# A change to a kernel

A Trainium2 kernel in raw Bass. Each change is traced through the code before it is run; then its result is given, and at the end why.

## The inputs

From the reference program:

~~~python
kernel_name = 'mk_hybrid_d1_jaxref_r4_0a2a10'
~~~

The reference program's inputs, by name, type and shape:

~~~text
L0_attn_a_x: float32 [4, 1024, 256]
L0_attn_a_W_in: float32 [3, 256, 256]
L0_attn_a_b_in: float32 [3, 256]
L0_attn_a_params_log: float32 [3, 256]
L0_attn_a_W_mid: float32 [2, 256, 256]
L0_attn_a_b_mid: float32 [2, 256]
L0_attn_a_w1_w: float32 [256, 256]
L0_attn_a_w1_b: float32 [256]
L0_attn_a_w2_w: float32 [256, 256]
L0_attn_a_w2_b: float32 [256]
L0_attn_a_ln_g: float32 [256]
L0_attn_a_ln_b: float32 [256]
L0_attn_b_Wq: float32 [512, 256]
L0_attn_b_Wkv_down: float32 [64, 256]
L0_attn_b_Wk_up: float32 [512, 64]
L0_attn_b_Wv_up: float32 [512, 64]
L0_attn_b_Wo: float32 [256, 512]
L0_ffn_weight: float32 [256, 256]
L0_ffn_bias: float32 [256]
L0_ffn_so_conv_w: float32 [64, 4]
L0_ffn_so_conv_b: float32 [64]
L0_ffn_so_gamma: float32 [64]
L0_ffn_so_beta: float32 [64]
L0_ffn_so_lin_w: float32 [256, 64]
L0_ffn_so_lin_b: float32 [256]
L0_ffn_si_conv_w: float32 [64, 4]
L0_ffn_si_conv_b: float32 [64]
L0_ffn_si_gamma: float32 [64]
L0_ffn_si_beta: float32 [64]
L0_ffn_si_lin_w: float32 [256, 64]
L0_ffn_si_lin_b: float32 [256]
~~~

## The kernel

This version passes the check below. Parts that the changes do not touch are left out, as marked.

~~~python
import math
from contextlib import ExitStack
import concourse.bass as bass
from concourse import mybir
F32 = mybir.dt.float32
F16 = mybir.dt.float16
BF16 = mybir.dt.bfloat16
ALU = mybir.AluOpType
ACT = mybir.ActivationFunctionType
X = mybir.AxisListType.X
P = 128
ROWS = 4096
D = 256
# ... lines 14 to 16 left out
TPC = CH // P
NT = ROWS // P
BATCH = 4
TIME = ROWS // BATCH
NH = 8
HD = 64
TOPK = 32
ROUNDS = TOPK // 8
EPS = 1e-5
PI = 3.141592653589793
ROUND_MAGIC = 1.5 * 2.0 ** 23
TWO_PI_HI = 6.28125
TWO_PI_LO = 2.0 * PI - TWO_PI_HI
TAKEN = -3.0e38
M_UNIT = 64.0
SM_SCALE = HD ** -0.5
P_SHIFT = 8 * math.log(2.0) / SM_SCALE
RING = TIME // P
GROUP = 4
GROUPS = NH // 2
# ... lines 37 to 42 stand in the diff
                        so_conv_w, so_conv_b, so_gamma, so_beta, so_lin_w, so_lin_b,
                        si_conv_w, si_conv_b, si_gamma, si_beta, si_lin_w, si_lin_b, out):
    ctx = ExitStack()
    with ctx:
        def sb(name, shape, dt=F32):
            return ctx.enter_context(nc.sbuf_tensor(name, shape, dt))
        def sem(name):
            return ctx.enter_context(nc.semaphore(name))
        x_rows = x_in.rearrange("b (n p) c -> p (b n) c", p=P)
        out_rows = out.rearrange("b (n p) c -> p (b n) c", p=P)
        x = sb("x", [P, NT, D])
        rs = sb("rs", [P, NT, 2])
        ident = sb("ident", [P, P])
        ident16 = sb("ident16", [P, P], F16)
        minus_ident16 = sb("minus_ident16", [P, P], F16)
        q_store = nc.dram_tensor("q_store", [2, AHEAD, NH, HD, TIME], F16)
# ... lines 59 to 93 left out
        def carve(shape, dt=F32, parts=P):
            n = 1
            for s in shape:
                n *= s
            words = n if dt == F32 else (n + 1) // 2
            a = arena[0:parts, room[0]:room[0] + words]
            room[0] += words
            assert room[0] <= ARENA, room[0]
            if dt != F32:
                a = a.bitcast(dt)
            if len(shape) == 2:
                a = a.rearrange("p (a b) -> p a b", a=shape[0])
            if len(shape) == 3:
                a = a.rearrange("p (a b c) -> p a b c", a=shape[0], b=shape[1])
            return a
# ... lines 109 to 128 left out
        front_at = room[0]
        turned = [[carve([KB2, CH]) for _ in range(2)] for _ in range(2)]
        pa, pb = carve([KB2, CH]), carve([KB2, CH])
        ta, tb = carve([KB2, CH]), carve([KB2, CH])
        v = [carve([KB2, CH]) for _ in range(2)]
        g = v
        after_setup = room[0]
        h = [[carve([KB2, CH]) for _ in range(2)] for _ in range(2)]
        outT, outT2, y1T = carve([KB2, CH]), carve([KB2, CH]), carve([KB2, CH])
        yhat = carve([TPC, D])
        yst6, ymv = carve([TPC, 6]), carve([TPC, 2])
        yve, yrs = carve([TPC]), carve([TPC])
        room[0] = 0
        z_rows = (zrow, carve([TPC, D]))
        front_row = (zrow, arena[:, front_at:front_at + TPC * D].rearrange("p (a b) -> p a b", a=TPC))
# ... lines 144 to 150 stand in the diff
        ex = [carve([2, D]) for _ in range(2)]
        exr = [carve([2, D]) for _ in range(2)]
        sm = [carve([2]) for _ in range(2)]
        rinv = [carve([2]) for _ in range(2)]
        dd = [carve([2, D]) for _ in range(2)]
        sx = [carve([D]) for _ in range(2)]
        sxT = [carve([KB2, P]) for _ in range(2)]
        xb = [carve([D]) for _ in range(2)]
        fs = [carve([D]) for _ in range(2)]
        gs = [carve([D]) for _ in range(2)]
        ob = [carve([D]) for _ in range(2)]
        obx = [carve([D]) for _ in range(2)]
        after_ffn = room[0]
        room[0] = after_rows
        pr = carve([RING, CH])
        pr_hi = [carve([TIME // P, CH], F16) for _ in range(2)]
        pr_lo = [carve([TIME // P, CH], F16) for _ in range(2)]
# ... lines 168 to 172 left out
        kB = [carve([TIME], F16) for _ in range(2)]
        kA = [carve([TIME], F16) for _ in range(2)]
        lat = [carve([TIME // P, 1 + 2 * HD], F16) for _ in range(2)]
        mx = [carve([TPC]) for _ in range(2)]
        mx_half = [carve([TPC, 2]) for _ in range(2)]
        mx_row = [carve([TPC], F16) for _ in range(2)]
# ... lines 179 to 182 left out
        oT = [carve([NH // 2, P]) for _ in range(2)]
# ... lines 184 to 201 left out
        ps = [psum[:, i, :] for i in range(8)]
# ... lines 203 to 224 left out
        s_z = sem("s_z")
        s_zh = sem("s_z_half_chunk_pool")
        s_tps = sem("s_zT_psum")
# ... lines 228 to 230 left out
        n_p = sem("n_next_rstd")
# ... lines 232 to 311 left out
        LN_FFN1, LN_ATTN, LN_FFN2 = NCH, 2 * NCH, 3 * NCH
        ITEMS = NH * 2
        KT = TIME // P
        MX = TPC
        L_STEPS = 10
        ALL = BATCH * ITEMS
        FINALS = TIME // P
        QUERY_AT = {(0, 0): (1, 0), (1, 0): (1, 1), (4, 0): (2, 0), (5, 0): (2, 1), (7, 0): (3, 0), (8, 0): (3, 1),
                    (12, 0): (4, 0), (13, 0): (4, 1)}
        OUT_TURN_AT = {(1, 1): 0, (2, 1): 1, (3, 1): 2, (4, 1): 3, (6, 1): 4, (7, 1): 5, (13, 1): 6, (15, 1): 7}
        OUT_FINAL_AT = {(2, 0): 0, (3, 0): 1, (5, 1): 2, (6, 0): 3, (9, 0): 4, (10, 0): 5, (14, 1): 6, (0, 1): 7}
        TURN_AT = {(8, 1): (0, 0), (9, 1): (0, 1), (10, 1): (1, 0), (11, 1): (1, 1)}
        KEYS_AT = {(11, 0): 0, (12, 1): 1}
        LATENT_AT = {(14, 0): 0, (15, 0): 1}
        ROWS_AT = {(2, 4): 0, (2, 5): 1, (3, 4): 2, (3, 5): 3, (6, 4): 4, (6, 5): 5, (9, 4): 6, (9, 5): 7}
        BESIDE = (4, 3)
# ... lines 328 to 335 stand in the diff
            11: (("query", 0, 0, 7), ("latent", 0, None, 3)),
            12: (("query", 0, 1, 7),),
            13: (("query", 0, 2, 7),),
            14: (("query", 0, 3, 7), ("turn", 1, 0, 2), ("turn", 1, 1, 3)),
            15: (("keys", 1, None, 7),),
            16: (("query", 1, 0, 7), ("latent", 1, None, 3)),
            17: (("query", 1, 1, 7),),
            18: (("query", 1, 2, 7),),
            19: (("query", 1, 3, 7), ("turn", 2, 0, 2), ("turn", 2, 1, 3)),
            20: (("keys", 2, None, 7),),
            21: (("query", 2, 0, 7),),
            22: (("query", 2, 1, 7), ("latent", 2, None, 3)),
            23: (("query", 2, 2, 7),),
            24: (("query", 2, 3, 7), ("turn", 3, 0, 2), ("turn", 3, 1, 3)),
            25: (("keys", 3, None, 7),),
            26: (("query", 3, 0, 7), ("latent", 3, None, 3)),
# ... lines 352 to 355 left out
        group_of = {("ffn", 0): NCH, ("ffn", 1): NCH + 1}
        for B in range(BATCH + 1):
            for what in ((("ffn", 2 * B + 2),) if B + 1 < BATCH else ()) + (
                    (("out", 2 * B - 3),) if B > 1 else ()) + (
                    (("ffn", 2 * B + 3),) if B + 1 < BATCH else ()) + (
                    (("out", 2 * B - 2),) if B else ()) + (
                    (("out", 2 * B - 1),) if B == BATCH else ()):
                group_of[what] = NCH + len(group_of)
# ... lines 364 to 368 left out
        def over_chunks(engine, step):
            for n in range(NCH):
                step(n, n % 2, behind=n > 0, ahead1=n + 1 < NCH, ahead2=n + 2 < NCH, ahead4=n + 4 < NCH)
# ... lines 372 to 436 left out
        def _(sp):
            for dst, src in small:
                sp.dma_start(dst, src, allow_slow_non_contiguous=True).then_inc(s_w1, 16)
# ... lines 440 to 443 left out
            for dst, src in matrices:
                sp.dma_start(dst, src).then_inc(s_w2, 16)
            sp.wait_ge(s_x, 16)
            sp.dma_start(x[:, TPC:2 * TPC, :], x_rows[:, TPC:2 * TPC, :]).then_inc(s_x, 16)
            for dst, src in large:
                sp.dma_start(dst, src, allow_slow_non_contiguous=True).then_inc(s_w, 16)
# ... lines 450 to 492 left out
        def _(pool):
# ... lines 494 to 506 left out
            nc.gpsimd.tensor_scalar(minus_ident16[:, :], ident16[:, :], -1.0, 0.0, ALU.mult, ALU.add).then_inc(s_const, 1)
            for name, s in with_credit.items():
                pool.sem_inc(s, CREDIT[name])
            def rstd(n, of):
                pool.wait_ge(ln_c, n * 8 + 8)
                pool.sem_inc(s_turn, 1)
                nc.gpsimd.tensor_scalar(var_eps[:, :], mv[:, :, 1], EPS, 1.0, ALU.add, ALU.mult).then_inc(ln_p, 1)
                nc.gpsimd.tensor_scalar(neg_mean[:, :], mv[:, :, 0], -1.0, 0.0, ALU.mult, ALU.add).then_inc(ln_p, 1)
                pool.wait_ge(ln_p, n * 4 + 2)
                nc.gpsimd.tensor_tensor(rs[:, bass.ds(of * TPC, TPC), 0], var_eps[:, :],
                                        minus_half[:, 0:TPC], ALU.pow).then_inc(ln_p, 1)
                pool.wait_ge(ln_p, n * 4 + 3)
                nc.gpsimd.tensor_tensor(rs[:, bass.ds(of * TPC, TPC), 1], neg_mean[:, :],
                                        rs[:, bass.ds(of * TPC, TPC), 0], ALU.mult).then_inc(ln_p, 1)
            def turned_back(n, part):
                pool.wait_ge(l_dve, n * L_STEPS + 4)
                nc.gpsimd.tensor_tensor((pa, pb)[part], g[0], (cosT, sinT)[part], ALU.mult).then_inc(l_pool, 1)
            def turned_whole(n):
                pool.wait_ge(l_dve, n * L_STEPS + L_STEPS)
            def add_ln_bias(n):
                pool.wait_ge(s_z, n + 1)
                rows = x[:, bass.ds(n * TPC, TPC), :]
                nc.gpsimd.tensor_tensor(rows, rows, lnb.unsqueeze(1).to_broadcast([P, TPC, D]),
                                        ALU.add).then_inc(l_xb, 1)
            def rstd2(n):
# ... lines 532 to 534 left out
                nc.gpsimd.tensor_scalar(yve, ymv[:, :, 1], EPS, 1.0, ALU.add, ALU.mult).then_inc(l_r2, 1)
                pool.wait_ge(l_r2, n * 2 + 1)
                nc.gpsimd.tensor_tensor(yrs, yve, minus_half[:, 0:TPC], ALU.pow).then_inc(l_r2, 1)
            def residual(n):
# ... lines 539 to 541 left out
                nc.gpsimd.tensor_tensor(rows, rows, yhat, ALU.add).then_inc(l_x, 1)
            def next_rstd(t, group, n, part=(0, 1, 2)):
                g4 = group * 4
                tiles = bass.ds(t, n)
                if 0 in part:
                    pool.wait_ge(n_d, group + 1)
                    if not (isinstance(group, int) and group == 0):
                        pool.wait_ge(n_p, g4)
                    pool.sem_inc(s_turn, 1)
                    nc.gpsimd.tensor_tensor(nve[:, 0:n], nmv[:, tiles, 1], eps_c[:, 0:n], ALU.add).then_inc(n_p, 1)
                    nc.gpsimd.tensor_tensor(nnm[:, 0:n], nmv[:, tiles, 0], minus_one[:, 0:n],
                                            ALU.mult).then_inc(n_p, 1)
                if 1 in part:
                    pool.wait_ge(n_p, g4 + 2)
                    nc.gpsimd.tensor_tensor(rs[:, tiles, 0], nve[:, 0:n], minus_half[:, 0:n], ALU.pow).then_inc(n_p, 1)
                if 2 in part:
                    pool.wait_ge(n_p, g4 + 3)
                    nc.gpsimd.tensor_tensor(rs[:, tiles, 1], nnm[:, 0:n], rs[:, tiles, 0], ALU.mult).then_inc(n_p, 1)
            rstd(0, 0)
# ... lines 561 to 563 left out
            nc.gpsimd.tensor_tensor(scaled, scaled, gam.unsqueeze(1).to_broadcast([P, 2 * KB2, D]),
                                    ALU.mult).then_inc(s_scaled, 1)
# ... lines 566 to 568 left out
            for k in range(KB2):
                nc.gpsimd.tensor_scalar(decT[:, k, :], decT[:, k, :], decay[:, k:k + 1], 0.0,
                                        ALU.add, ALU.add).then_inc(s_decay, 1)
            rstd(1, 1)
# ... lines 573 to 578 left out
            turned_back(0, 0)
            turned_back(0, 1)
            rstd(2, 2)
            turned_whole(0)
            add_ln_bias(0)
            def lru_step(n, c, behind, ahead1, ahead2, ahead4):
                if ahead1:
                    turned_back(n + 1, 0)
                if behind:
                    rstd2(n - 1)
                if ahead1:
                    turned_back(n + 1, 1)
                    turned_whole(n + 1)
                if behind:
                    residual(n - 1)
# ... lines 594 to 603 stand in the diff
                pool.wait_ge(s_tps, turns)
                for j in (2, 3):
                    last = nc.gpsimd.tensor_scalar(dst[:, j, :], x[:, of * TPC + j, :], rs[:, of * TPC + j, 0:1],
                                                   rs[:, of * TPC + j, 1:2], ALU.mult, ALU.add)
                last.then_inc(s_zh, 1)
            over_chunks(pool, lru_step)
            rstd2(NCH - 1)
            residual(NCH - 1)
            pool.wait_ge(n_p, 4 * (NCH - 1))
            half_rows(NCH - 2, front_row[0], 2 * (LN_FFN1 + NCH - 3))
            def bn(f):
                pool.wait_ge(f_bst, (NCH + 1) * (f + 1))
                nc.gpsimd.tensor_scalar(bn_var[:, :], bmv[:, 1:2], EPS, 1.0, ALU.add, ALU.mult).then_inc(f_bn, 1)
                pool.wait_ge(f_bn, 5 * f + 1)
                nc.gpsimd.tensor_tensor(bn_tmp[:, :], bn_var[:, :], minus_half[:, 0:1], ALU.pow).then_inc(f_bn, 1)
                pool.wait_ge(f_bn, 5 * f + 2)
                nc.gpsimd.tensor_tensor(bn_scale[:, :], bn_tmp[:, :], bnp[:, 1:2], ALU.mult).then_inc(f_bn, 1)
                pool.wait_ge(f_bn, 5 * f + 3)
                nc.gpsimd.tensor_tensor(bn_var[:, :], bmv[:, 0:1], bn_scale[:, :], ALU.mult).then_inc(f_bn, 1)
                pool.wait_ge(f_bn, 5 * f + 4)
                nc.gpsimd.tensor_tensor(bn_bias[:, :], bnp[:, 2:3], bn_var[:, :], ALU.subtract).then_inc(f_bn, 1)
            def tail(f, t, p):
# ... lines 626 to 628 left out
                nc.gpsimd.tensor_tensor(dd[p][:, 1, :], ex[p][:, 1, :], exr[p][:, 1, :],
# ... lines 630 to 632 left out
                nc.gpsimd.tensor_tensor(sx[p], dd[p][:, 1, :], zf[t % Z_RING], ALU.mult).then_inc(f_s, 1)
                pool.wait_ge(f_er, T * 2 + 2 + CREDIT["f_er"])
                nc.gpsimd.tensor_tensor(dd[p][:, 0, :], ex[p][:, 0, :], exr[p][:, 0, :],
                                        ALU.subtract).then_inc(f_d, 1)
                nc.gpsimd.tensor_tensor(xb[p].unsqueeze(1), x[:, bass.ds(t, 1), :],
                                        fbias[:, :].unsqueeze(1), ALU.add).then_inc(f_xb, 1)
                pool.wait_ge(f_d, T * 2 + 2)
                pool.wait_ge(f_fs, T + 1 + CREDIT["f_fs"])
                nc.gpsimd.tensor_tensor(ob[p], fs[p], dd[p][:, 0, :], ALU.mult).then_inc(f_ob, 1)
                pool.wait_ge(f_ob, T + 1)
                pool.wait_ge(f_xb, T + 1)
                nc.gpsimd.tensor_tensor(obx[p], ob[p], xb[p], ALU.add).then_inc(f_obx, 1)
# ... lines 645 to 647 left out
                nc.gpsimd.tensor_tensor(x[:, bass.ds(t, 1), :], gs[p].unsqueeze(1), obx[p].unsqueeze(1),
                                        ALU.add).then_inc(f_x, 1)
            def rstd_of(kind, chunk):
                next_rstd(chunk * TPC, group_of[kind, chunk], TPC)
            def duplicate(G, c):
                cs = slice(c * CH, c * CH + CH)
                for odd in range(2):
                    slot, src = (2 * G + odd) % Q_RING, HD * odd
                    pool.wait_ge(a_q, query_no(G, c) * 2 + odd + 1)
                    nc.gpsimd.tensor_scalar(qA[HD - src:P - src, slot, cs], qA[src:src + HD, slot, cs], 1.0, 0.0,
                                            ALU.mult, ALU.add).then_inc(a_dup, 1)
                pool.wait_ge(a_dup, query_no(G, c) * 2 + 2)
            def ffn(f):
                bn(f)
                if f == 0:
                    for m, (rows, value) in enumerate((
                            (lat[0][:, :, 0:1], 1.0), (lat[1][:, :, 0:1], 1.0), (qB_words[HD:P, :], 0.0), (kB_words[HD:P, :], 0.0),
                            (kB[0][HD:HD + 1, :], M_UNIT), (kB[1][HD:HD + 1, :], M_UNIT))):
                        pool.wait_ge(s_prep, 4 + m)
                        nc.gpsimd.memset(rows, value).then_inc(s_prep, 1)
                    pool.wait_ge(s_prep, 4 + CLEARED)
                for t in range(NT):
# ... lines 670 to 675 stand in the diff
            ffn(0)
            def low(W, kt):
                c = W % 2
                pool.wait_ge(a_hi, W * KT + kt + 1)
                nc.gpsimd.tensor_tensor(pr_lo[c][:, kt, :], pr[:, kt, :], pr_hi[c][:, kt, :],
                                        ALU.subtract).then_inc(a_lP, 1)
            for W in range(ALL):
                B, w = W // ITEMS, W % ITEMS
                wait_from(pool, a_ops, W - 1)
                for kt in LOW_POOL:
                    low(W, kt)
                    if kt in (3, 7):
                        what, n, part = beside(W, kt // 7)
                        if what == "query":
                            pool.wait_ge(a_lP, low_done(W, kt))
                            duplicate(n, part)
                if w in STATS_AT and AHEAD <= B + 1 < BATCH:
                    rstd_of("ffn", 2 * B + 2 + STATS_AT[w])
# ... lines 694 to 697 left out
            for n in range(NCH):
# ... lines 699 to 703 left out
                pool.wait_ge(n_p, 4 * group_of["out", n] + 4)
                half_rows(n, z_rows[n % 2], 2 * (LN_FFN2 + n - 1) if n > 1 else 2 * LN_FFN2)
            ffn(1)
        @block.scalar
        def _(act):
            act.wait_ge(s_w1, N_W1)
            nc.scalar.activation(expd, prm[:, P_LOG:P_LOG + 6], ACT.Exp).then_inc(s_act0, 1)
            act.wait_ge(s_act0, 1)
            nc.scalar.activation(decay, expd[:, 0:2], ACT.Exp, scale=-1.0).then_inc(s_act0, 1)
            act.wait_ge(s_gam, 16)
            nc.scalar.activation(gam, gam, ACT.Exp).then_inc(s_gam, 1)
            act.wait_ge(s_ang, 1)
            nc.scalar.activation(trig, ang_n, ACT.Sin).then_inc(s_act0, 1)
            def z_rows_of(of, dst, rows=TPC):
                act.sem_inc(s_turn, 1)
                for j in range(rows):
                    t = of * TPC + j
                    last = nc.scalar.activation(dst[:, j:j + 1, :], x[:, bass.ds(t, 1), :], ACT.Identity,
                                                bias=rs[:, bass.ds(t, 1), 1], scale=rs[:, bass.ds(t, 1), 0])
                last.then_inc(s_z, 1)
            def zT_chunk(n, c, banks):
                for k in range(KB2):
                    act.wait_ge(s_tps, n * 2 + k + 1)
                    nc.scalar.activation(zT[c][:, k, :], ps[banks + k][:, :], ACT.Copy).then_inc(s_zT, 1)
            def lru_z(n, c):
                act.wait_ge(ln_p, n * 4 + 4)
                if not (isinstance(n, int) and n == 0):
                    act.wait_ge(s_tps, n * 2)
# ... lines 732 to 744 left out
            def put(n, dsts, cols):
                act.wait_ge(s_pe0, n + 1)
                src = ps[4 + n % 2][:, 0:cols]
                if len(dsts[0].shape) == 3:
                    src = src.rearrange("p (h d) -> p h d", d=HD)
                for dst in dsts:
                    last = nc.scalar.activation(dst, src, ACT.Copy)
# ... lines 752 to 768 left out
            def lru_step(n, c, behind, ahead1, ahead2, ahead4):
# ... lines 770 to 776 left out
                for m in range(KB2):
                    act.wait_ge(l_ops, n * 2 + m + 1)
                    nc.scalar.activation(outT[:, m, :], ps[4 + m][:, :], ACT.Identity,
                                         bias=obias[:, m:m + 1]).then_inc(l_o, 1)
                    nc.scalar.activation(outT2[:, m, :], ps[4 + m][:, :], ACT.Identity,
                                         bias=obias2[:, m:m + 1]).then_inc(l_o, 1)
# ... lines 783 to 786 left out
                for m in range(KB2):
                    act.wait_ge(l_y1ps, n * 2 + m + 1)
                    nc.scalar.activation(y1T[:, m, :], ps[6 + m][:, :], ACT.Gelu,
                                         bias=prm[:, W1B + m:W1B + m + 1]).then_inc(l_y1, 1)
                if n >= NCH - 2:
                    front_rows(2 * (n - NCH + 2) + 1)
            def front_rows(m):
                act.wait_ge(n_p, 4 * m + 4)
                act.wait_ge(s_tps, 2 * (LN_FFN1 + m - 1) if m > 1 else 2 * LN_FFN1)
# ... lines 796 to 804 left out
            for m in range(5, NCH):
                zT_chunk(LN_FFN1 + m, m % 2, 2 * (m % 2))
                if m + 1 < NCH:
                    front_rows(m + 1)
            def z_tile(t, dst):
                return nc.scalar.activation(dst.unsqueeze(1), x[:, bass.ds(t, 1), :], ACT.Identity,
                                            bias=rs[:, bass.ds(t, 1), 1], scale=rs[:, bass.ds(t, 1), 0])
            def ffn_z(f, t):
                T = t + f * NT
                wait_from(act, f_s, T - Z_RING + 1)
                z_tile(t, zf[t % Z_RING]).then_inc(f_z, 1)
            def ffn_zT(f, t, p):
                T = t + f * NT
                act.wait_ge(f_tps, T + 1)
                nc.scalar.activation(zfT[p], ps[0][:, 0:D].rearrange("p (k c) -> p k c", k=KB2),
                                     ACT.Copy).then_inc(f_zT, 1)
# ... lines 821 to 827 stand in the diff
                if not (isinstance(T, int) and T < 2):
                    act.wait_ge(f_d, T * 2 - 2)
                    act.wait_ge(f_ri, T - 1)
                for i in range(2):
                    act.wait_ge(f_k[i], T * 8 + 1)
# ... lines 833 to 839 stand in the diff
                for i in (1, 0):
                    act.wait_ge(f_k[i], T * 8 + 8)
                    nc.scalar.activation(exr[p][:, i, :], wk[p][:, i, 1, :], ACT.Exp,
                                         bias=nm[p][:, i:i + 1]).then_inc(f_er, 1)
            def ffn_gs(f, t, p):
                T = t + f * NT
                act.wait_ge(f_gps, T + 1)
                nc.scalar.activation(gs[p], ps[6][:, 0:D], ACT.Copy, scale=rinv[p][:, 1:2]).then_inc(f_gs, 1)
            def ffn_fs(f, t, p):
                T = t + f * NT
                act.wait_ge(f_ri, T + 1)
                act.wait_ge(f_fps, T + 1)
                nc.scalar.activation(fs[p], ps[5][:, 0:D], ACT.Copy, scale=rinv[p][:, 0:1]).then_inc(f_fs, 1)
            def ffn_sT(f, t, p):
                T = t + f * NT
                act.wait_ge(f_sps, T + 1)
                nc.scalar.activation(sxT[p], ps[4][:, 0:D].rearrange("p (k c) -> p k c", k=KB2),
                                     ACT.Copy).then_inc(f_sT, 1)
            def gelu(at, cols):
                return nc.scalar.activation(xcT[:, at:at + cols], xcT[:, at:at + cols], ACT.Gelu,
                                            bias=bn_bias[:, 0:1], scale=bn_scale[:, 0:1])
            def ffn(f):
                base = LN_FFN2 if f else LN_FFN1
                if f:
                    ready = [4 * group_of["out", n] + 4 for n in range(NCH)]
                    act.wait_ge(n_p, ready[1])
                    for c in range(2):
                        z_rows_of(c, z_rows[c], 2)
                    zT_chunk(base, 0, 0)
                    for n in range(NCH - 2):
                        c = n % 2
                        act.wait_ge(n_p, ready[n + 2])
                        z_rows_of(n + 2, z_rows[c], 2)
                        zT_chunk(n + (base + 1), 1 - c, 2 * (1 - c))
                    zT_chunk(base + NCH - 1, 1, 2)
                for p in range(2):
                    ffn_z(f, p)
                    ffn_zT(f, p, p)
                act.wait_ge(f_bn, 5 * (f + 1))
                act.wait_ge(f_xc, NCH * (f + 1))
                for t in range(2):
                    gelu(t * P, P).then_inc(f_g01, 1)
# ... lines 882 to 889 stand in the diff
                    ffn_z(f, t + 2)
                    ffn_rest(f, t, q)
                    if f == 0:
                        head_first(t)
                    ffn_zT(f, t + 2, q)
# ... lines 895 to 901 stand in the diff
                ffn_rest(f, NT - 2, 0)
                ffn_exp(f, NT - 1, 1)
                ffn_sT(f, NT - 2, 0)
                ffn_fs(f, NT - 2, 0)
                ffn_gs(f, NT - 2, 0)
                ffn_rest(f, NT - 1, 1)
                ffn_sT(f, NT - 1, 1)
                ffn_fs(f, NT - 1, 1)
                ffn_gs(f, NT - 1, 1)
            def attn_row(B, r):
                c, j = r // TPC, r % TPC
                t = (B * 2 + c) * TPC + j
                if j == 0:
                    act.wait_ge(n_p, 4 * group_of["ffn", B * 2 + c] + 4)
                last = nc.scalar.activation(z_rows[c][:, j, :], x[:, t, :], ACT.Identity,
                                            bias=rs[:, t, 1:2], scale=rs[:, t, 0:1])
                if j == TPC - 1:
                    last.then_inc(s_z, 1)
            def turned(B, c, k, bank):
                n = LN_ATTN + B * 2 + c
                act.wait_ge(s_tps, n * 2 + k + 1)
# ... lines 923 to 942 left out
            def max_scaled(W):
                act.wait_ge(a_mw, W + 1)
                wait_from(act, a_qm, 16 * (W - 1))
                nc.scalar.activation(mx_row[W % 2], mx[W % 2], ACT.Copy, scale=-1.0 / M_UNIT,
                                     bias=P_SHIFT / M_UNIT).then_inc(a_cv, 1)
            def exps(W, kt):
# ... lines 949 to 951 left out
                nc.scalar.activation(pr[:, kt, :], ps[6 + kt % 2][:, :], ACT.Exp, scale=SM_SCALE).then_inc(a_P, 1)
# ... lines 953 to 958 left out
            def head_first(t):
                for what, k, part, bank in HEAD_AT.get(t - 1, ()):
# ... lines 961 to 971 left out
                        n = k * GROUPS + part
                        if k > 1 and part == 0:
                            act.wait_ge(s_qst[k - 2], 2 * GROUPS * 16)
                        act.wait_ge(h_qps, n + 1)
                        nc.scalar.activation(staged[n % (2 * GROUPS)][:, 0, :], ps[bank][:, :],
                                             ACT.Copy).then_inc(h_qhi, 1)
            def head_second(t):
                for what, k, part, bank in HEAD_AT.get(t - 1, ()):
                    B, c = k // 2, k % 2
                    if what == "keys":
                        act.wait_ge(h_kmps, k + 1)
                        nc.scalar.activation(kA[B][HD:P, c * CH:c * CH + CH], ps[bank][HD:P, :],
                                             ACT.Copy).then_inc(a_kl, 1)
                    if what == "query":
                        n = k * GROUPS + part
# ... lines 987 to 994 stand in the diff
            for W in range(ALL):
                B, w = W // ITEMS, W % ITEMS
                for kt in range(KT):
                    exps(W, kt)
                    if kt:
                        high(W, kt - 1)
                    if kt in (2, 3, 6, 7):
                        what, n, part = beside(W, kt // 6)
                        bank = BESIDE[kt // 6]
                        if what == "query":
                            query(n, part, kt % 2 if kt < 6 else kt - 6, bank)
                        if kt in (2, 6):
                            if what == "out_turn":
                                out_turned(n, bank)
                            if what == "turn":
# ... lines 1010 to 1016 left out
                    if (w, kt) in ROWS_AT and AHEAD <= B + 1 < BATCH:
                        attn_row(B + 1, ROWS_AT[w, kt])
# ... lines 1019 to 1021 left out
            ffn(1)
        @block.vector
        def _(dve):
# ... lines 1025 to 1032 left out
            link(nc.vector.tensor_scalar(ang[:, 2:4], expd[:, 2:4], PI / 2, None, ALU.add))
            link(nc.vector.tensor_scalar(ang_n, ang, 1.0 / (2 * PI), ROUND_MAGIC, ALU.mult, ALU.add))
            link(nc.vector.tensor_scalar(ang_n, ang_n, ROUND_MAGIC, None, ALU.subtract))
            link(nc.vector.scalar_tensor_tensor(out=ang, in0=ang_n, scalar=-TWO_PI_HI, in1=ang,
                                                op0=ALU.mult, op1=ALU.add))
            link(nc.vector.scalar_tensor_tensor(out=ang, in0=ang_n, scalar=-TWO_PI_LO, in1=ang,
                                                op0=ALU.mult, op1=ALU.add))
            nc.vector.tensor_scalar(ang_n, ang, -3.1415925, 3.1415925, ALU.max, ALU.min).then_inc(s_ang, 1)
            for q in range(4):
                link(nc.vector.tensor_tensor(gbias[:, q:q + 1], prm[:, B_IN + q:B_IN + q + 1],
                                             expd[:, 4 + q % 2:5 + q % 2], ALU.mult))
            link(nc.vector.tensor_tensor(obias, prm[:, B_IN + 4:B_IN + 6], prm[:, B_MID:B_MID + 2], ALU.add))
            link(nc.vector.tensor_tensor(obias, obias, prm[:, B_MID + 2:B_MID + 4], ALU.subtract))
            link(nc.vector.tensor_tensor(obias2, obias, prm[:, W2B:W2B + 2], ALU.add))
# ... lines 1047 to 1081 left out
            link(nc.vector.tensor_tensor(norm, trig[:, 0:2], trig[:, 0:2], ALU.mult))
            link(nc.vector.tensor_tensor(ang[:, 0:2], trig[:, 2:4], trig[:, 2:4], ALU.mult))
            link(nc.vector.tensor_tensor(norm, norm, ang[:, 0:2], ALU.add))
            link(nc.vector.tensor_scalar(norm, norm, -0.5, 1.5, ALU.mult, ALU.add))
            for k in range(KB2):
                link(nc.vector.tensor_tensor(cosT[:, k, 0:1], trig[:, 2 + k:3 + k], norm[:, k:k + 1], ALU.mult))
                link(nc.vector.tensor_tensor(sinT[:, k, 0:1], trig[:, k:k + 1], norm[:, k:k + 1], ALU.mult))
            m = 1
            while m < CH:
# ... lines 1091 to 1093 left out
                for k in range(KB2):
                    cm, sm_ = cosT[:, k, m - 1:m], sinT[:, k, m - 1:m]
                    c0, s0 = cosT[:, k, 0:m], sinT[:, k, 0:m]
                    nc.vector.tensor_scalar(ta[:, k, 0:m], s0, sm_, None, ALU.mult).then_inc(s_chain, 1)
                    nc.vector.tensor_scalar(tb[:, k, 0:m], c0, sm_, None, ALU.mult).then_inc(s_chain, 1)
                steps[0] += 4
                dve.wait_ge(s_chain, steps[0])
                for k in range(KB2):
                    cm, sm_ = cosT[:, k, m - 1:m], sinT[:, k, m - 1:m]
                    c0, s0 = cosT[:, k, 0:m], sinT[:, k, 0:m]
                    nc.vector.scalar_tensor_tensor(out=cosT[:, k, m:2 * m], in0=c0, scalar=cm, in1=ta[:, k, 0:m],
                                                   op0=ALU.mult, op1=ALU.subtract).then_inc(s_chain, 1)
                    nc.vector.scalar_tensor_tensor(out=sinT[:, k, m:2 * m], in0=s0, scalar=cm, in1=tb[:, k, 0:m],
                                                   op0=ALU.mult, op1=ALU.add).then_inc(s_chain, 1)
# ... lines 1108 to 1111 left out
            def turned_in(n, qs):
                wait_from(dve, l_dve, (n - 1) * L_STEPS + 2)
                for q in qs:
                    e, m = q // 2, q % 2
                    dve.wait_ge(l_ups, n * 4 + q + 1)
                    for part, table in enumerate((cosT, sinT)):
                        nc.vector.scalar_tensor_tensor(out=turned[e][part][:, m, :], in0=ps[u_bank(n, q)][:, :],
                                                       scalar=gbias[:, q:q + 1], in1=table[:, m, :],
                                                       op0=ALU.add, op1=ALU.mult).then_inc(l_u, 1)
            def sums(n):
                dve.wait_ge(l_u, n * 8 + 8)
                wait_from(dve, l_dve, n * L_STEPS)
                nc.vector.tensor_tensor(v[0], turned[0][0], turned[1][1], ALU.add).then_inc(l_dve, 1)
                nc.vector.tensor_tensor(v[1], turned[1][0], turned[0][1], ALU.subtract).then_inc(l_dve, 1)
            def scan(n, c, e):
                base = n * L_STEPS
                dve.wait_ge(l_dve, base + 1 + e)
                for k in range(KB2):
                    first = 0.0 if c == 0 else h[0][e][:, k, CH - 1:CH]
                    nc.vector.tensor_tensor_scan(g[e][:, k, :], decT[:, k, :], v[e][:, k, :], first,
                                                 ALU.mult, ALU.add).then_inc(l_dve, 1)
            def turned_back(n, c):
# ... lines 1134 to 1136 left out
                nc.vector.tensor_tensor(ta, g[1], sinT, ALU.mult).then_inc(l_dve, 1)
                nc.vector.tensor_tensor(tb, g[1], cosT, ALU.mult).then_inc(l_dve, 1)
# ... lines 1139 to 1145 left out
                nc.vector.tensor_tensor(hi, pb, tb, ALU.add).then_inc(l_dve, 1)
# ... lines 1147 to 1156 left out
            def centred(n):
# ... lines 1158 to 1161 left out
                for j in range(TPC):
                    nc.vector.scalar_tensor_tensor(out=yhat[:, j, :],
                                                   in0=ps[6 + j // 2][:, D * (j % 2):D * (j % 2) + D],
                                                   scalar=ymv[:, j, 0:1], in1=lng,
                                                   op0=ALU.subtract, op1=ALU.mult).then_inc(l_yc, 1)
# ... lines 1167 to 1189 left out
            def conv_matrix():
                dve.wait_ge(s_prep, 4)
                for k, i in ((0, 0), (0, 1), (1, 0), (1, 1)):
                    link(nc.vector.tensor_reduce(conv[:, k, i * QUAD:i * QUAD + QUAD],
                                                 cvs[:, k, i, :].rearrange("p (g f) -> p g f", f=4), X, ALU.add))
                dve.sem_inc(s_dve_conv, 1)
            def features(f, n):
                dve.wait_ge(f_xc_ps, f * NCH + n + 1)
                nc.vector.tensor_scalar(xcT[:, n * CH:n * CH + CH], ps[xc_bank(f, n)][:, :], bnp[:, 0:1], None,
                                        ALU.add).then_inc(f_xc, 1)
                dve.wait_ge(f_xc, f * NCH + n + 1)
                nc.vector.bn_stats(bst[:, n:n + 1, :], xcT[:, n * CH:n * CH + CH]).then_inc(f_bst, 1)
            def lru_step(n, c, behind, ahead1, ahead2, ahead4):
# ... lines 1203 to 1219 left out
                if ahead4:
# ... lines 1221 to 1226 left out
                    next_stats((n - 1) * TPC, (n - 1) * TPC, n - 1, TPC)
                if n == 3:
                    conv_matrix()
                if n == 4:
                    bias_row(0, 0)
                    bias_row(32, 0)
                if n == 5:
                    bias_row(64, 1)
                if n >= NCH - 2:
                    features(0, 2 * (n - NCH + 2))
            over_chunks(dve, lru_step)
            stats2(NCH - 1)
            centred(NCH - 1)
            features(0, 3)
            features(0, 4)
# ... lines 1242 to 1254 stand in the diff
            def topk_first(f, t, p):
                T = t + f * NT
                if not (isinstance(T, int) and T < 2):
                    dve.wait_ge(f_er, T * 2 - 2 + CREDIT["f_er"])
                dve.wait_ge(f_lg, T + 1)
                dve.sem_inc(s_turn, 1)
                topk_round(f, t, p, 0)
                topk_round(f, t, p, 1)
            def topk_rest(f, t, p):
                topk_round(f, t, p, 2)
                topk_round(f, t, p, 3)
            def over_sums(f, t, p):
                T = t + f * NT
                if not (isinstance(T, int) and T < 2):
                    dve.wait_ge(f_gs, T - 1 + CREDIT["f_gs"])
# ... lines 1270 to 1272 left out
            def ffn(f):
# ... lines 1274 to 1286 left out
            def stats_of(kind, chunk, part=(0, 1, 2)):
                group = group_of[kind, chunk]
# ... lines 1289 to 1305 left out
            def final(J, bank):
                dve.wait_ge(a_fm, J + 1)
                nc.vector.tensor_tensor(x[:, J, :], x[:, J, :], ps[bank][:, 0:D], ALU.add).then_inc(a_fx, 1)
# ... lines 1309 to 1323 left out
            def normalise(W):
# ... lines 1325 to 1329 left out
                nc.vector.tensor_tensor(o_sb[B % 2][:, c * TPC:c * TPC + TPC, hh * HD:hh * HD + HD],
                                        o[:, :, 1:1 + HD],
                                        rden.unsqueeze(2).to_broadcast([P, TPC, HD]), ALU.mult).then_inc(a_O, 1)
# ... lines 1333 to 1337 left out
            def head(t):
                if t in HEAD_STATS_AT:
                    chunk = HEAD_STATS_AT[t]
                    dve.wait_ge(f_x, chunk * TPC + TPC + CREDIT["f_x"])
                    stats_of("ffn", chunk)
            ffn(0)
# ... lines 1344 to 1347 left out
            for W in range(ALL):
                B, w = W // ITEMS, W % ITEMS
                for kt in range(KT):
# ... lines 1351 to 1354 left out
                    if kt == 5 and w in STATS_AT and AHEAD <= B + 1 < BATCH:
                        chunk = 2 * B + 2 + STATS_AT[w]
                        dve.wait_ge(f_x, chunk * TPC + TPC + CREDIT["f_x"])
                        stats_of("ffn", chunk)
# ... lines 1359 to 1376 left out
            ffn(1)
        @block.tensor
        def _(pe):
            mm = nc.tensor.matmul
            def transposes(n, rows, banks):
                pe.wait_ge(s_z, n + 1)
                for k in range(KB2):
# ... lines 1384 to 1386 left out
                    last.then_inc(s_tps, 1)
# ... lines 1388 to 1413 left out
            def lru_step(n, c, behind, ahead1, ahead2, ahead4):
# ... lines 1415 to 1490 left out
            for a in range(NH // 2):
                o = bank_for(8 + a)
                pe.wait_ge(s_ev0, 5 + a)
                for r in (0, HD):
                    last = mm(o[r:r + HD, 0:D], wv_n[r:r + HD, a, :], woT[r:r + HD, a, :], start=True, stop=True)
                last.then_inc(s_pe0, 1)
            for k in range(KB2):
                for odd in range(2):
                    o = bank_for(12 + 2 * k + odd)
                    for a in range(NH // 2):
                        rows = slice(HD * odd, HD * odd + HD)
                        last = mm(o[:, a * HD:a * HD + HD], wq_n[rows, a, k * P:k * P + P], wk_n[rows, a, :],
                                  start=True, stop=True)
                    last.then_inc(s_pe0, 1)
            lru_u(1, 1, (2, 3))
# ... lines 1506 to 1514 stand in the diff
                if not (isinstance(T, int) and T == 0):
                    pe.wait_ge(f_zT, T + 0)
                z = zf[t % Z_RING]
                for k in range(KB2):
                    last = nc.tensor.transpose(ps[0][:, k * P:k * P + P], z[:, k * P:k * P + P], ident[:, :])
                last.then_inc(f_tps, 1)
            def ffn_logits(f, t, p):
                T = t + f * NT
                if not (isinstance(T, int) and T == 0):
                    pe.wait_ge(f_lg, T + 0)
                mm(ps[1][:, :], bias_ones[:, :], bias_rows[:, :], start=True, stop=False)
                if t < 2:
                    pe.wait_ge(f_g01, 2 * f + t + 1)
                else:
                    pe.wait_ge(f_xa_all, NCH * f + t // TPC + 1)
                mm(ps[1][:, :], xcT[:, t * P:t * P + P], lin[:, :], start=False, stop=True).then_inc(f_lps, 1)
# ... lines 1531 to 1548 left out
            def ffn(f):
                if f == 0:
                    for n in range(4, NCH):
                        front_turn(n)
                        feature_chunk(0, n - 1)
                    feature_chunk(0, NCH - 1)
                else:
                    for n in range(2):
                        pe.wait_ge(s_zh, 3 + n)
                        transposes(LN_FFN2 + n, z_rows[n], 2 * n)
                    for n in range(NCH):
                        feature_chunk(1, n)
                        if n + 2 < NCH:
                            pe.wait_ge(s_zh, 5 + n)
                            transposes(LN_FFN2 + n + 2, z_rows[n % 2], 2 * (n % 2))
                for p in range(2):
                    ffn_z_turned(f, p, p)
                for p in range(2):
                    ffn_logits(f, p, p)
# ... lines 1568 to 1574 stand in the diff
                    if f == 0:
                        head_first(t)
            read = [None, None]
            head_read = {}
            def turn(B, c, k, bank):
                n = LN_ATTN + B * 2 + c
                pe.wait_ge(s_z, n + 1)
                for j in range(TPC):
                    last = nc.tensor.transpose(ps[bank][:, j * P:j * P + P], z_rows[c][:, j, k * P:k * P + P],
                                               ident[:, :])
                last.then_inc(s_tps, 1)
            def keys(B, c, bank, k):
                if k == 0:
                    pe.wait_ge(s_zT, (LN_ATTN + B * 2 + c) * 2 + 2)
                last = mm(ps[bank][:, :], WdT[:, k, :], zT[c][:, k, :], start=k == 0, stop=k == KB2 - 1)
                if k:
                    last.then_inc(a_kps, 1)
            def query(G, c, bank, k):
                if k == 0:
                    pe.wait_ge(s_zT, (LN_ATTN + G // GROUPS * 2 + c) * 2 + 2)
# ... lines 1595 to 1619 left out
            def slot_work(W, slot, half):
# ... lines 1621 to 1639 left out
                if what == "turn" and half == 0:
                    turn(n, part[0], part[1], bank)
                    read[slot] = (s_zT, (LN_ATTN + n * 2 + part[0]) * 2 + part[1] + 1)
# ... lines 1643 to 1683 left out
            def head_first(t):
                for what, k, part, bank in HEAD_AT.get(t, ()):
# ... lines 1686 to 1688 left out
                    if what == "turn":
                        turn(B, c, part, bank)
                        head_read[bank] = (s_zT, (LN_ATTN + k) * 2 + part + 1)
# ... lines 1692 to 1706 left out
            def head_second(t):
                for what, k, part, bank in HEAD_AT.get(t - 1, ()):
# ... lines 1709 to 1725 left out
            ffn(0)
# ... lines 1727 to 1758 left out
            ffn(1)
# ... lines 1760 to 1781 left out
~~~

## The check

Each version is built for the chip and then run in the instruction-level simulator with its race detector on. The run must end, and the outputs must be finite and agree with the reference within bounds. A version can fail by a data race, a semaphore race, a deadlock, NaN or inf, wrong values, a read of memory that it has not written, or a refusal by the build. The simulator fills memory that was never written with NaN and refuses most reads of bytes that still belong to an earlier tile.

## Change 1, to the kernel above

~~~diff
--- before.py
+++ after.py
@@ -37,6 +37,7 @@
 Q_RING = 4
 Z_RING = 4
 AHEAD = 2
+LG_RING = 3
 B_IN, P_LOG, B_MID, W1B, W2B = 0, 6, 12, 16, 18
 def hybrid_block_kernel(nc, x_in, W_in, b_in, params_log, W_mid, b_mid, w1_w, w1_b, w2_w, w2_b,
                         ln_g, ln_b, Wq, Wkv_down, Wk_up, Wv_up, Wo, f_weight, f_bias,
@@ -144,7 +145,7 @@
         after_rows = room[0]
         zf = [carve([D]) for _ in range(Z_RING)]
         zfT = [carve([KB2, P]) for _ in range(2)]
-        lg = [carve([2, D]) for _ in range(2)]
+        lg = [carve([2, D]) for _ in range(LG_RING)]
         wk = [carve([2, 2, D]) for _ in range(2)]
         m8 = [carve([2, ROUNDS, 8]) for _ in range(2)]
         nm = [carve([2]) for _ in range(2)]
@@ -328,8 +329,8 @@
         HALVES = 2 * TPC
         MAX_BANKS = 3
         HEAD_STATS_AT = {6: 0, 10: 1, 14: 2, 18: 3}
-        HEAD_ROWS_AT = {8: (0, 1), 9: (2, 3), 12: (4,), 13: (5,), 14: (6, 7), 16: (8,), 17: (9,), 18: (10,), 19: (11,),
-                        21: (12,), 22: (13,), 23: (14,), 24: (15,)}
+        HEAD_ROWS_AT = {7: (0, 1), 8: (2, 3), 11: (4,), 12: (5,), 13: (6, 7), 15: (8,), 16: (9,), 17: (10,), 18: (11,),
+                        20: (12,), 21: (13,), 22: (14,), 23: (15,)}
         HEAD_AT = {
             9: (("turn", 0, 0, 2), ("turn", 0, 1, 3)),
             10: (("keys", 0, None, 7),),
@@ -594,10 +595,10 @@
                 if n == 0:
                     add_ln_bias(1)
                     rstd(3, 3)
+                if ahead4:
+                    rstd(n + 4, n + 4)
                 if ahead2:
                     add_ln_bias(n + 2)
-                if ahead4:
-                    rstd(n + 4, n + 4)
                 if behind:
                     next_rstd((n - 1) * TPC, n - 1, TPC)
             def half_rows(of, dst, turns):
@@ -670,6 +671,18 @@
                     tail(f, t, t % 2)
                     if f == 0 and t in HEAD_STATS_AT:
                         rstd_of("ffn", HEAD_STATS_AT[t])
+                    if f == 0:
+                        head_rows(t)
+            def head_rows(t):
+                for r in HEAD_ROWS_AT.get(t, ()):
+                    k, j = r // TPC, r % TPC
+                    if j == 0:
+                        pool.wait_ge(n_p, 4 * group_of["ffn", k] + 4)
+                        pool.wait_ge(s_tps, 2 * (LN_ATTN + max(0, k - 1)) if k != 1 else 2 * LN_ATTN)
+                    last = nc.gpsimd.tensor_scalar(z_rows[k % 2][:, j, :], x[:, r, :], rs[:, r, 0:1], rs[:, r, 1:2],
+                                                   ALU.mult, ALU.add)
+                    if j == TPC - 1:
+                        last.then_inc(s_z, 1)
             next_rstd((NCH - 1) * TPC, NCH - 1, TPC)
             pool.wait_ge(n_p, 4 * NCH)
             half_rows(NCH - 1, front_row[1], 2 * (LN_FFN1 + NCH - 2))
@@ -821,7 +834,7 @@
             def ffn_logits(f, t, p):
                 T = t + f * NT
                 act.wait_ge(f_lps, T + 1)
-                nc.scalar.activation(lg[p], ps[1][:, :].rearrange("p (k c) -> p k c", k=2),
+                nc.scalar.activation(lg[t % LG_RING], ps[1][:, :].rearrange("p (k c) -> p k c", k=2),
                                      ACT.Copy).then_inc(f_lg, 1)
             def ffn_exp(f, t, p):
                 T = t + f * NT
@@ -833,7 +846,7 @@
                 nc.scalar.activation(nm[p], m8[p][:, :, 0, 0], ACT.Copy, scale=-1.0).then_inc(f_nm, 1)
                 act.wait_ge(f_nm, T + 1)
                 for i in range(2):
-                    nc.scalar.activation(ex[p][:, i, :], lg[p][:, i, :], ACT.Exp, bias=nm[p][:, i:i + 1],
+                    nc.scalar.activation(ex[p][:, i, :], lg[t % LG_RING][:, i, :], ACT.Exp, bias=nm[p][:, i:i + 1],
                                          accum_out=sm[p][:, i:i + 1]).then_inc(f_e, 1)
             def ffn_rest(f, t, p):
                 T = t + f * NT
@@ -882,8 +895,8 @@
                 gelu(2 * P, CH - 2 * P).then_inc(f_xa_all, 1)
                 for n in range(1, NCH):
                     gelu(n * CH, CH).then_inc(f_xa_all, 1)
-                    if n in (1, 3):
-                        ffn_logits(f, n // 2, n // 2)
+                    if n in (1, 3, 5):
+                        ffn_logits(f, n // 2, 0)
                 ffn_exp(f, 0, 0)
                 for t in range(NT - 2):
                     q = t % 2
@@ -895,7 +908,8 @@
                     ffn_exp(f, t + 1, 1 - q)
                     ffn_sT(f, t, q)
                     ffn_fs(f, t, q)
-                    ffn_logits(f, t + 2, q)
+                    if t + 3 < NT:
+                        ffn_logits(f, t + 3, 1 - q)
                     if f == 0:
                         head_second(t)
                     ffn_gs(f, t, q)
@@ -987,8 +1001,6 @@
                         act.wait_ge(h_qmps, n + 1)
                         nc.scalar.activation(staged[n % (2 * GROUPS)][:, 1, :], ps[bank][:, :],
                                              ACT.Copy).then_inc(h_qlo, 1)
-                for r in HEAD_ROWS_AT.get(t, ()):
-                    attn_row(r // (2 * TPC), r % (2 * TPC))
             ffn(0)
             max_scaled(0)
             act.wait_ge(f_x, NT + CREDIT["f_x"])
@@ -1242,13 +1254,13 @@
             def topk_round(f, t, p, r):
                 T = t + f * NT
                 for i in range(2):
-                    src = lg[p][:, i, :] if r == 0 else wk[p][:, i, (r - 1) % 2, :]
+                    src = lg[t % LG_RING][:, i, :] if r == 0 else wk[p][:, i, (r - 1) % 2, :]
                     if r:
                         dve.wait_ge(f_k[i], T * 8 + 2 * r)
                         dve.sem_inc(s_turn, 1)
                     nc.vector.max(m8[p][:, i, r, :], src).then_inc(f_k[i], 1)
                 for i in range(2):
-                    src = lg[p][:, i, :] if r == 0 else wk[p][:, i, (r - 1) % 2, :]
+                    src = lg[t % LG_RING][:, i, :] if r == 0 else wk[p][:, i, (r - 1) % 2, :]
                     dve.wait_ge(f_k[i], T * 8 + 2 * r + 1)
                     dve.sem_inc(s_turn, 1)
                     nc.vector.match_replace(wk[p][:, i, r % 2, :], m8[p][:, i, r, :], src, TAKEN).then_inc(f_k[i], 1)
@@ -1506,9 +1518,6 @@
             pe.wait_ge(s_ev0, 16)
             pe.wait_ge(s_par, 2)
             over_chunks(pe, lru_step)
-            def ffn_front(f, t, p):
-                ffn_z_turned(f, t, p)
-                ffn_logits(f, t, p)
             def ffn_z_turned(f, t, p):
                 T = t + f * NT
                 pe.wait_ge(f_z, T + 1)
@@ -1568,7 +1577,11 @@
                 for t in range(NT):
                     ffn_full(f, t, t % 2)
                     if t + 2 < NT:
-                        ffn_front(f, t + 2, t % 2)
+                        ffn_z_turned(f, t + 2, t % 2)
+                    if t == 0:
+                        ffn_logits(f, 2, 0)
+                    if t + 3 < NT:
+                        ffn_logits(f, t + 3, 1 - t % 2)
                     if f == 0:
                         head_second(t)
                     ffn_in(f, t, t % 2)
~~~

### Trace

1. Hunks in diff order.
- `LG_RING = 3`: a new constant.
- `lg`: three [2, D] fp32 buffers instead of two, which moves later FFN carves up by 512 words.
- `HEAD_ROWS_AT`: every key one tile earlier.
- Pool `lru_step`: `rstd(n + 4, n + 4)` moves ahead of `add_ln_bias(n + 2)`; touches `ln_c`, `ln_p`, `rs`, `s_z`, `l_xb`.
- Pool `ffn`: new `head_rows`, writing `z_rows`, reading `x` and `rs`, waiting `n_p` and `s_tps`, raising `s_z`.
- Scalar `ffn_logits` and `ffn_exp`: index `lg[t % LG_RING]`.
- Scalar gelu loop: logits at n = 1, 3, 5.
- Scalar tile loop: logits of t + 3.
- Scalar `head_second`: `attn_row` calls removed.
- Vector `topk_round`: `lg[t % LG_RING]`.
- PE: `ffn_front` removed; logits issued for 2 at t == 0, then for t + 3; `ps[1]`, `f_lps`, `f_lg`.

2. Space. From `after_rows`, in words: zf 1024, zfT 512, lg 1536, wk 2048, m8 128, nm 4, ex 1024, exr 1024, sm 4, rinv 4, dd 1024, and seven pairs of 512 (sx, sxT, xb, fs, gs, ob, obx) 3584. The sum is 11916, against 11404 before. The attention overlay from the same start has pr 4096, pr_hi 2 x 2048 and pr_lo 2 x 2048, that is 12288. The FFN region still ends 372 words below the end of `pr_lo`, and that larger overlay already fitted. The growth therefore reaches neither the arena limit nor the head buffers (`lat`, `kA`, `kB`) carved after `pr_lo`. Lines 168 to 172 are left out, but they come after this point.

3. The `rstd`/`add_ln_bias` swap. `rstd(n + 4)` waits `ln_c` at (n + 4) * 8 + 8 and touches no `x`. At n = 0 the order becomes rstd(3), rstd(4), add_ln_bias(2), so `ln_p` still counts chunks in order. The postponed `add_ln_bias(2)` waits `s_z` at 3, raised by Scalar's z rows of chunk 2, which need `ln_p` at 12, already met. The DVE lines that lead to the statistics of chunk n + 4 are left out. No printed wait makes them depend on `l_xb`, so no cycle shows here.

4. `head_rows` on Pool. The operands are SBUF fp32 tiles with two [P, 1] scalars, the same form as `half_rows`; no PSUM is touched. Does each chunk have its rstd in time? Chunk 0 at t = 7 waits `n_p` at 4 * 8 + 4 = 36, which `rstd_of("ffn", 0)` at t = 6 supplies. Chunks 1, 2, 3 start at t = 11, 15, 20, after rstd at 10, 14, 18. The bytes of `x` were finished before DVE's statistics, whose `n_d` Pool waited on.

5. Is a `z_rows` slot overwritten too soon? For k = 0 and k = 1 the wait is `s_tps` at 32, all front turns. For k = 2 it is 34, the two turns of chunk 0 (n = 16). For k = 3 it is 36, those of chunk 1. Slots are k % 2, so each wait covers the last reader of its slot.

6. Can `s_z` be met by two engines' increments? Scalar has given 16 before Pool's `bn(0)` can pass, since the features behind `f_bst` need the transposes that waited on `s_z`. Pool then gives 17 to 20 at t = 8, 13, 18, 23, while PE's turns sit at t = 9, 14, 19, 24. Scalar's next increments follow `act.wait_ge(f_x, NT + CREDIT["f_x"])`, which comes after Pool's tile 31. The counts are ordered.

7. Ring slots of `lg`. Scalar's copy of tile t + 3 reuses the slot of tile t. In loop t it follows `ffn_exp(t + 1)`, which is issued after `ffn_rest(t)` with its waits `f_k[i], T * 8 + 8`, so DVE has finished reading tile t. The Scalar reads of `ex` for tile t precede it too, and `f_er`/`f_s` chains stand behind them. Slots 0, 1, 2 for the first three tiles are distinct. For f = 1 the index uses t, not T, so tile 0 reuses slot 0 after tile 30; all of FFN 0 is finished by then.

8. Now the hand-over of logits at the start of f = 0. Scalar order: `ffn_z(0)`, `ffn_zT(0)`, `ffn_z(1)`, `ffn_zT(1)`, the first gelus, then n = 1 with `ffn_logits(f, 0, 0)`, n = 3 with tile 1, n = 5 with tile 2, the remaining gelus, `ffn_exp(f, 0, 0)`, and only then the loop whose t = 0 trip issues `ffn_z(f, t + 2)`. At n = 5 the wait is `act.wait_ge(f_lps, T + 1)` with T = 2, so `f_lps` >= 3.

9. Who raises `f_lps` to 3? PE order: `ffn_z_turned` 0 and 1, `ffn_logits` 0 and 1 (giving 1 and 2), then t = 0: `ffn_full(f, 0, 0)`, `ffn_z_turned(f, 2, 0)`, and after it `if t == 0: ffn_logits(f, 2, 0)`. The third increment lies behind `ffn_z_turned` of tile 2.

10. What does that call wait for? Its first printed line is `pe.wait_ge(f_z, T + 1)`, here `f_z` >= 3. The printed increments of `f_z` are `z_tile(t, zf[t % Z_RING]).then_inc(f_z, 1)` in `ffn_z`, called for tiles 0 and 1 before the gelus and for tile 2 only in the Scalar loop at t = 0. So `f_z` stands at 2 when Scalar reaches n = 5. Could a credit lift it? Credited waits are written with `+ CREDIT[...]`; this one has no such term.

11. The cycle is closed. Scalar at n = 5 needs `f_lps` 3; PE gives that after passing `f_z` 3; Scalar gives `f_z` 3 after n = 5. In the earlier version Scalar copied tile 2's logits in the loop, behind `ffn_z(2)`, so the same PE order was harmless. Could PE reorder? The Trainium skill's page on TensorE says that MATMULs keep program order and only LDWEIGHTS is pulled ahead; a semaphore wait on the sequencer is not passed. The body of `ffn_full` is left out, but whatever it waits on can only add to the stall.

12. Later trips, briefly. In loop t PE issues logits t + 3 after `ffn_z_turned(t + 2)`, and Scalar copies t + 3 after `ffn_z(t + 2)` and `ffn_zT(t + 2)`; those would agree. PE's `f_lg` >= T guards `ps[1]`. The fault is confined to the preloaded third tile, and f = 0 meets it first.

13. Weighing. Space, the Pool rows, the `s_z` counts and the ring slots close on printed lines. The wait cycle of steps 8 to 11 holds on every schedule and is reached in the first FFN, before any output. The forecast is a deadlock between Scalar at `f_lps` 3 and PE at `f_z` 3.

Verdict before the run: it deadlocks (chance of passing: 3 in 100).

### Result

The version deadlocked.

~~~text
DeadlockException: Deadlock detected!
simulate(): machine quiescent with 9 timeline(s) still parked — deadlock:
  Core 0: ACT waits for PE, PE waits for ACT.
  The program has branches, so an instruction said to be still to come may never run.
  Core 0: ACT is stuck at I-3481 (Activation, kernel.py:837): f_logits_psum (Sem153) is 2 and must be >= 3. PE I-15459 (Matmult, kernel.py:1539) would add 1, but comes 4 instructions after I-15453, where PE is stuck; 61 more instructions would add to it.
  Core 0: PE is stuck at I-15453 (EventSemaphore, just before kernel.py:1528): f_z (Sem149) is 2 and must be >= 3. ACT I-3490 (Activation, kernel.py:823) would add 1, but comes 8 instructions after I-3481, where ACT is stuck; 61 more instructions would add to it.
  Core 0: PL is stuck at I-732 (EventSemaphore, just before kernel.py:630): f_exp (Sem158) is 0 and must be >= 2. ACT I-3488 (Activation, kernel.py:849) would add 1, but comes 6 instructions after I-3481, where ACT is stuck; 127 more instructions would add to it.
  Core 0: SP is stuck at I-122 (DMACopy, kernel.py:460): h_query_low (Sem176) is 0 and must be >= 1. ACT I-3823 (Activation, kernel.py:1002) would add 1, but comes 195 instructions after I-3481, where ACT is stuck; 15 more instructions would add to it.
  Core 0: DVE is stuck at I-9290 (Reciprocal, kernel.py:1284): f_exp (Sem1
~~~

## Trying a fix

Steps 8 to 11 found it: ACT at line 837 holds `f_logits_psum` 2 of 3, PE before line 1528 holds `f_z` 2 of 3. Tile 2's PE logits must precede `ffn_z_turned(f, 2, 0)`; moving them keeps Scalar's early copy.

~~~diff
--- before.py
+++ after.py
@@ -1577,8 +1577,8 @@
                 for t in range(NT):
                     ffn_full(f, t, t % 2)
+                    if t == 0:
+                        ffn_logits(f, 2, 0)
                     if t + 2 < NT:
                         ffn_z_turned(f, t + 2, t % 2)
-                    if t == 0:
-                        ffn_logits(f, 2, 0)
                     if t + 3 < NT:
                         ffn_logits(f, t + 3, 1 - t % 2)
~~~

Tile 2's logits now need only `f_lg` 2 and the first chunk's `f_xa_all`, both raised by Scalar before n = 5. The run already passed `ffn_full(f, 0, 0)`. Scalar can then reach `ffn_z` of tile 2, and the `f_lps` total stays 32 per FFN. The remaining risk is a race or a second stall behind the first: Pool's `head_rows` and the second FFN have not run yet, and some bodies are left out. Chance of passing: 82 in 100.

The patched version passed the check.

The run confirms that the cycle is gone and shows no second fault in either FFN; the patched version was not run on a chip. The patch cures the fault and keeps all of the change. It gives up only having tile 2's transposes issued ahead of its logits at t = 0. By the printed waits the same call could also stand before PE's tile loop, beside those of tiles 0 and 1; that was not run. No hunk was tested alone.

## Why change 1 failed

The rule comes from the code's program order per engine and its semaphore counts: an increment that stands behind a wait cannot help to meet that wait. A chip would hang as well: the Trainium skill's page on debugging hangs lists unsatisfiable semaphore waits as a cause.

The trace in hindsight. The forecast of a deadlock was right, and steps 8 to 11 decided it.

Step 7 is false in "The Scalar reads of `ex` for tile t precede it too": `ffn_exp` writes `ex` and reads `lg[t % LG_RING]`; it is that read of `lg` which precedes the slot's reuse on Scalar's queue.

Step 11's caution about the unprinted `ffn_full` is settled: PE got past it at t = 0 and stuck in `ffn_z_turned`. The doubts of steps 2 to 7 and 12 did not show in the patched version, which keeps those lines. Step 3 rested on left-out DVE lines, and step 6's total of 16 on left-out front rows.

To carry over. When an instruction that waits moves earlier on one engine, check on the producing engine which waits stand before the instruction that feeds it, and whether any of those waits is released, directly or through other engines, only by something that the first engine issues after the moved instruction.
